# A change to a kernel

A Trainium2 kernel in raw Bass. Each change is traced through the code before it is run; then its result is given, and at the end why.

## The inputs

From the reference program:

~~~python
kernel_name = 'mk_conv_preact_d4_conv_nchw8_r4_adc212'
~~~

The reference program's inputs, by name, type and shape:

~~~text
x: float32 [2, 8, 256, 256]
L0_conv_w1: float32 [8, 256, 1024]
L0_conv_b1: float32 [8, 1024]
L0_conv_w2: float32 [8, 1024, 256]
L0_conv_b2: float32 [8, 256]
L1_conv_weight: float32 [8, 8, 3, 3]
L1_conv_bias: float32 [8]
L2_conv_w1: float32 [8, 256, 1024]
L2_conv_b1: float32 [8, 1024]
L2_conv_w2: float32 [8, 1024, 256]
L2_conv_b2: float32 [8, 256]
L3_conv_w1: float32 [8, 256, 1024]
L3_conv_b1: float32 [8, 1024]
L3_conv_w2: float32 [8, 1024, 256]
L3_conv_b2: float32 [8, 256]
~~~

## The kernel

This version passes the check below. Parts that the changes do not touch are left out, as marked.

~~~python
from contextlib import ExitStack
import concourse.bass as bass
import concourse.mybir as mybir
F32 = mybir.dt.float32
F32R = mybir.dt.float32r
ALU = mybir.AluOpType
ACT = mybir.ActivationFunctionType
AX = mybir.AxisListType
B, C, N, D, H = 2, 8, 256, 256, 1024
PART = 128
DC = D // PART
NC = N // PART
TOK = B * N
HT = H // PART
NPAIR = C // 2
LAYERS = 3
EXPERTS = LAYERS * C
BCOLS = C * HT + C * DC
GN_EPS = 1e-5
RING = 4
GROUPS = 2
SPAN = PART // GROUPS
KS = 3
ROWS = PART // C
OUTR = ROWS - (KS - 1)
NBLK = -(-D // OUTR)
DP = OUTR * (NBLK - 1) + ROWS
NP = N + 2
TILES = -(-NBLK // 2)
CRING, HRING = 4, 3
BEHIND = 3
BANKS = 3
BOTH = tuple(range(B))
HALVED = (C - 1, C)
PASSES = [(E, bs) for E in range(EXPERTS) for bs in (((0,), (1,)) if E in HALVED else (BOTH,))]
UNITS = HT * len(PASSES)
FINAL = len(PASSES) - 1
def pass_of(E, b):
    return next(p for p, (e, bs) in enumerate(PASSES) if e == E and b in bs)
def first_pass(E):
    return pass_of(E, 0)
def last_pass(E):
    return pass_of(E, B - 1)
def unit(p, t):
    return HT * p + t
def halved(p):
    return len(PASSES[p][1]) == 1
def width(p):
    return N * len(PASSES[p][1])
SPLITS = [(p, b) for p, (E, bs) in enumerate(PASSES) for b in bs]
def split_no(p, b):
    return SPLITS.index((p, b))
def evicted_by(p):
    return DC * (p + 1)
PA, PB, PC, PD = (pass_of(E, b) for E in HALVED for b in range(B))
def split_steps():
    at = {}
    for p, b in SPLITS[2:]:
        if p == PD:
            at[unit(PC, 6)] = (p, b)
        elif p != PC:
            at[unit(p - 1, (4 if p == 2 else 2) + 2 * b)] = (p, b)
    return at
AHEAD = 2
def chunk(E, k):
    return (0, 1, 4, 2, 3, 5, 6, 7)[k] if E == 0 else k
def split_by(E, k):
    return 8 * E + [chunk(E, i) for i in range(8)].index(k) + 1
def weight_steps():
    at = {0: [(0, 2)], 1: [(0, 3), (0, 4)], 2: [(0, 5), (0, 6)], 3: [(0, 7)]}
    for E in range(1, EXPERTS):
        p = first_pass(E) - 1
        steps = [unit(p, t) for t in range(HT)]
        if E == 1:
            steps = [3, 4, 4, 5, 5, 6, 7, 7]
        elif E == C:
            steps = [unit(q, t) for q in (PA, PB) for t in (1, 3, 5, 7)]
        elif E == C + 1:
            steps = [unit(PC, 7)] + [unit(PD, t) for t in range(1, 8)]
        for k, u in enumerate(steps):
            at.setdefault(u, []).append((E, k))
    return at
SPLIT_AT = split_steps()
WEIGHTS_AT = weight_steps()
LAST = dict(evict=0, sums=1, aggregate=1, mean=3, eps=5, scale=6)
FIRST = dict(sums=13, aggregate=13, mean=14, eps=15, scale=16, split=17, round=18)
def usual(p):
    return dict(sums=unit(p, 0), aggregate=unit(p, 1), mean=unit(p, 3), variance=unit(p, 5), eps=unit(p, 6),
                scale=unit(p, 7))
JOBS = [
    (0, BOTH, -1, {}),
    (2, BOTH, -1, dict(sums=8, aggregate=8, mean=9, variance=10, eps=10, scale=11)),
    (4, BOTH, -1, usual(2)),
    (0, BOTH, 0, usual(3)),
    (6, BOTH, -1, usual(4)),
    (2, BOTH, 0, usual(5)),
    (4, BOTH, 0, usual(PA)),
    (6, (0,), 0, dict(early=unit(PA, 6), sums=unit(PB, 2), aggregate=unit(PB, 2), mean=unit(PB, 3),
                      variance=unit(PB, 4), eps=unit(PB, 4), scale=unit(PB, 5))),
    (6, (1,), 0, dict(early=unit(PB, 6))),
    (0, (0,), 0.5, {}),
    (0, (1,), 0.5, dict(sums=unit(PC, 2), aggregate=unit(PC, 2), mean=unit(PC, 4), variance=unit(PC, 5),
                        eps=unit(PC, 5), scale=unit(PC, 5))),
    (2, BOTH, 0.5, usual(PD)),
    (4, BOTH, 0.5, usual(pass_of(10, 0))),
    (6, BOTH, 0.5, usual(pass_of(12, 0))),
    (0, BOTH, 1, usual(pass_of(14, 0))),
    (2, BOTH, 1, usual(pass_of(16, 0))),
    (4, BOTH, 1, usual(pass_of(18, 0))),
    (6, BOTH, 1, usual(pass_of(20, 0))),
]
NJOBS = len(JOBS)
CONV_JOBS = {b: [J for J, (e, bs, of, _) in enumerate(JOBS) if of == 0 and b in bs] for b in range(B)}
LAST_CONV_JOB = {b: max(CONV_JOBS[b]) for b in range(B)}
LAST_JOB = LAST_CONV_JOB[B - 1]
FIRST_JOB = LAST_JOB + 1
def jobs_at(stage, u):
    return [J for J, job in enumerate(JOBS) if job[3].get(stage) == u]
def job_of(E, b):
    f, e = divmod(E, C)
    of = (-1, 0.5, 1)[f]
    return next(J for J, job in enumerate(JOBS) if job[2] == of and job[0] == e - e % 2 and b in job[1])
def halves(J):
    return (0,) if JOBS[J][2] == 0 else (0, 1)
def scaled(J):
    return sum(len(halves(j)) for j in range(J))
def weighed(J):
    return sum(len(job[1]) for job in JOBS[:J])
def rows_back(k):
    d, end = OUTR * k, min(OUTR * (k + 1), D)
    j = 1
    parts = []
    while d < end:
        n = min(end, (d // SPAN + 1) * SPAN) - d
        parts.append((j, n, d // PART, d % PART // SPAN, d % SPAN))
        d, j = d + n, j + n
    return parts
PIECES_BACK = sum(len(rows_back(k)) for k in range(NBLK))
def blocks(q):
    b, i = divmod(q, TILES)
    return b, slice(2 * i, min(2 * i + 2, NBLK))
def tile_width(q):
    b, own = blocks(q)
    return own.stop - own.start
def build(nc, x, w1, b1, w2, b2, cw, cb, out):
    x1_dram = nc.dram_tensor("x1_scratch", (C, DP, TOK), F32, kind="Internal").ap()
    with ExitStack() as ctx:
        def sb(name, shape, dt=F32, where=ctx):
            return where.enter_context(nc.sbuf_tensor(name, shape, dt))
        def bank(name):
            return ctx.enter_context(nc.psum_tensor(name, [PART, 512], F32))
        def sem(name):
            return ctx.enter_context(nc.semaphore(name))
        with ExitStack() as use:
            CN = sb("CN", [PART, CRING, 2, NP], F32, use)
# ... lines 156 to 158 left out
        XT = sb("XT", [PART, DC, C, B, N])
# ... lines 160 to 165 left out
        XN = sb("XN", [PART, DC, B, N])
# ... lines 167 to 171 left out
        gelu_table = sb("gelu_table", [PART, B])
        bias1_rows = sb("bias1_rows", [C * HT, LAYERS, PART])
        bias2_rows = sb("bias2_rows", [LAYERS * C * DC, PART])
        bias2_apart = sb("bias2_apart", [LAYERS * C * DC, PART])
        BT1 = sb("BT1", [PART, LAYERS, C * HT])
        BT2 = sb("BT2", [PART, LAYERS, C, DC])
        BN = sb("BN", [PART, 2, B, 2, 6])
        MV = sb("MV", [PART, B, 2])
        NEG = sb("NEG", [PART, B])
        DM = sb("DM", [PART, B])
        Q = sb("Q", [PART, B])
        VE = sb("VE", [PART, B])
        RS = sb("RS", [PART, B])
        ST = sb("ST", [PART, NJOBS, 2, 2 * B])
        CST = sb("CST", [PART, 2 * B])
# ... lines 187 to 201 left out
        BAND = sb("BAND", [PART, KS, ROWS, C], F32R)
        sb("spare_mid", [PART, 632])
        with ExitStack() as use:
            NAT = sb("NAT", [PART, NPAIR, B, 2, NC, D], F32, use)
        with ExitStack() as use:
            XFIN = sb("XFIN", [PART, 2, DC, B, N], F32, use)
            OUTT = sb("OUTT", [PART, B, NC, D], F32, use)
        XC = sb("XC", [PART, B, NBLK, NP])
        HR = sb("HR", [PART, 2, TOK])
        Hh = sb("Hh", [PART, RING, TOK], F32R)
        Hl = sb("Hl", [PART, RING, TOK], F32R)
        G1 = [bank(f"G1_{i}") for i in range(2)]
        ACC = [[bank(f"ACC_{i}_{m}") for m in range(DC)] for i in range(2)]
        STAT = bank("STAT")
        TR = bank("TR")
        ROT = [ACC[1][0], ACC[1][1], ACC[0][0], ACC[0][1]]
        x_first = [sem(f"x_first{i}") for i in range(2 * B)]
        x_in = [sem(f"x_in{g}") for g in range(1, NPAIR)]
        w1_first = [sem(f"w1_first{hh}") for hh in range(2)]
        w2_first = [sem(f"w2_first{hh}") for hh in range(2)]
        w1_in, w2_in, bias_in, conv_in = sem("w1_in"), sem("w2_in"), sem("bias_in"), sem("conv_in")
        consts, diag_zero = sem("consts"), sem("diag_zero")
        in_tr, in_evac_act, in_evac_dve = sem("in_tr"), sem("in_evac_act"), sem("in_evac_dve")
        bias_moved, bias_tr, bias1_t, bias2_t = sem("bias_moved"), sem("bias_tr"), sem("bias1_t"), sem("bias2_t")
        bn_done, mv_done, mean_mm, dm_done = sem("bn_done"), sem("mv_done"), sem("mean_mm"), sem("dm_done")
        q_done, var_mm, ve_done, rs_done, st_done = (sem("q_done"), sem("var_mm"), sem("ve_done"), sem("rs_done"),
                                                     sem("st_done"))
        whi, wlo = sem("whi"), sem("wlo")
        xn_done, xhi, xlo = sem("xn_done"), sem("xhi"), sem("xlo")
        g1_done, gelu_done, hhi, hlo, g2_done = (sem("g1_done"), sem("gelu_done"), sem("hhi"), sem("hlo"),
                                                 sem("g2_done"))
        evicted = sem("evicted")
        prep = sem("prep")
        x1_out, xc_in = sem("x1_out"), sem("xc_in")
        x1_last = [sem(f"x1_last{b}") for b in range(B)]
        xc_last = [sem(f"xc_last{b}") for b in range(B)]
        cst_done, pads = sem("cst_done"), sem("pads")
        cn_done, chi, clo, conv_mm, cadded = (sem("cn_done"), sem("chi"), sem("clo"), sem("conv_mm"), sem("cadded"))
        mean_fixed = sem("mean_fixed")
        x2_in = [sem(f"x2_in{b}") for b in range(B)]
        out_tr, out_evac = sem("out_tr"), sem("out_evac")
        final_in, final_done, final_dve = sem("final_in"), sem("final_done"), sem("final_dve")
        out_st = [sem(f"out_st{b}") for b in range(B)]
        block = ctx.enter_context(nc.Block())
        def wait(eng, s, value):
            if value > 0:
                eng.wait_ge(s, value)
        def acc(p, m):
            return ACC[p % 2][m][:, 0:width(p)]
        def conv_bank(q):
            return (ACC[PC % 2] + [TR])[q % BANKS]
        def w1_loaded(E):
            return 16 * min(E, C - 1) + 16 * GROUPS * max(E + 1 - C, 0)
        def w2_columns(w, E):
            return w.rearrange("p t (c g i) -> p (t c) g i", c=DC, g=GROUPS)
        def w2_stored(w, E):
            if E < C or E == EXPERTS - 1:
                return w2_columns(w, E)
            return w.rearrange("p t (c i g) -> p (t c) g i", c=DC, g=GROUPS)
        def bank_of(i):
            return ROT[i % 4] if i < 8 else TR
        def evacuated(i):
            return (in_evac_dve, i // 2 - 2) if i % 2 == 0 else (in_evac_act, i // 2 + 3)
        def same_slot(p):
            E, bs = PASSES[p]
            return [pass_of(E - 2, b) for b in bs] if E >= 2 else []
        @block.sync
        def _(sp):
            def load_x(g):
                for b in range(B):
                    sp.dma_start(NAT[:, g, b], x[b, 2 * g:2 * g + 2].rearrange("e (c p) d -> p e c d", p=PART)
                                 ).then_inc(x_in[g - 1], 16)
            def load_w1(E):
                f, e = divmod(E, C)
                wait(sp, wlo, split_by(E - 1, 3) if E else 0)
                if f == 0:
                    sp.dma_start(W1raw[:], w1[f][e].rearrange("(c p) h -> p c h", p=PART)).then_inc(w1_in, 16)
                    return
                for g in range(GROUPS):
                    sp.dma_start(W1raw[g:PART:GROUPS], w1[f][e].rearrange("(c g i) h -> g i c h", g=GROUPS, i=SPAN)[g]
                                 ).then_inc(w1_in, 16)
            def load_w2(E):
                f, e = divmod(E, C)
                wait(sp, wlo, 8 * E)
                sp.dma_start(W2raw[:], w2[f][e].rearrange("(t p) d -> p t d", p=PART)).then_inc(w2_in, 16)
            for i in range(2 * B):
                e, b = divmod(i, B)
                sp.dma_start(NAT[:, 0, b, e], x[b, e].rearrange("(c p) d -> p c d", p=PART)).then_inc(x_first[i], 16)
            for hh in range(2):
                sp.dma_start(W1raw[:, :, 512 * hh:512 * hh + 512],
                             w1[0][0][:, 512 * hh:512 * hh + 512].rearrange("(c p) h -> p c h", p=PART)
                             ).then_inc(w1_first[hh], 16)
                if hh == 0:
                    load_x(1)
                sp.dma_start(W2raw[:, HT // 2 * hh:HT // 2 * (hh + 1)],
                             w2[0][0][H // 2 * hh:H // 2 * (hh + 1)].rearrange("(t p) d -> p t d", p=PART)
                             ).then_inc(w2_first[hh], 16)
            for g in (2, 3):
                load_x(g)
            load_w1(1)
            load_w2(1)
            for i in range(C):
                sp.dma_start(conv_rep[i:PART:C], cw[:, i].rearrange("o a b -> o (a b)").unsqueeze(0)
                             .broadcast_to([ROWS, C, KS * KS])).then_inc(conv_in, 16)
            sp.dma_start(conv_out[:], cw.rearrange("o i a b -> o (i a b)").unsqueeze(0)
                         .broadcast_to([ROWS, C, C * KS * KS])).then_inc(conv_in, 16)
            sp.dma_start(conv_bias[:], cb.unsqueeze(0).broadcast_to([PART, C])).then_inc(conv_in, 16)
            def store_x1(e, bs, done):
                sp.wait_ge(evicted, evicted_by(pass_of(e, bs[-1])))
                cols = slice(bs[0] * N, (bs[-1] + 1) * N)
                rows = x1_dram[e, :, cols].rearrange("r (b n) -> r b n", n=N)
                for i, b in enumerate(bs):
                    sp.dma_start(rows[1:D + 1, i].rearrange("(c p) n -> p c n", p=PART), XT[:, :, e, b]
                                 ).then_inc(done, 16)
                    sp.dma_start(rows[D + 1:DP, i], XT[PART - 1:PART, DC - 1, e, b].unsqueeze(1)
                                 .broadcast_to([1, DP - D - 1, N])).then_inc(done, 16)
                sp.dma_start(rows[0:1], XT[0:1, 0, e, bs[0]:bs[-1] + 1]).then_inc(done, 16)
            def load_xc(e, bs, stored, value, done):
                if e == 0:
                    sp.wait_ge(in_tr, B * C)
                sp.wait_ge(stored, value)
                for b in bs:
                    first = x1_dram[e, 0:ROWS, b * N:(b + 1) * N]
                    windows = bass.AP(tensor=first.tensor, offset=first.offset,
                                      ap=[[TOK, ROWS], [OUTR * TOK, NBLK], [1, N]])
                    sp.dma_start(XC[e:PART:C, b, :, 1:N + 1], windows).then_inc(done, 16)
            def give_back(q):
                b, own = blocks(q)
                sp.wait_ge(cadded, q + 1)
                for j, n, c, g, i in rows_back(own.start):
                    sp.dma_start(XT[GROUPS * i + g:GROUPS * (i + n):GROUPS, c, :, b],
                                 XC[j * C:(j + n) * C, b, own.start, 1:N + 1]).then_inc(x2_in[b], 16)
            for E in range(2, C + 1):
                if E >= 3:
                    store_x1(E - 3, BOTH, x1_out)
                load_w1(E)
                if E >= 3:
                    load_xc(E - 3, BOTH, x1_out, 80 * (E - 2), xc_in)
                load_w2(E)
            store_x1(C - 2, BOTH, x1_out)
            load_xc(C - 2, BOTH, x1_out, 80 * (C - 1), xc_in)
            for b in range(B):
                store_x1(C - 1, (b,), x1_last[b])
                load_xc(C - 1, (b,), x1_last[b], 48, xc_last[b])
            for q in range(B * TILES):
                give_back(q)
            load_w1(C + 1)
            load_w2(C + 1)
            for E in range(C + 2, 2 * C):
                load_w1(E)
                load_w2(E)
            def store_out(e, b, n):
                if e == C - 1 and b == B - 1:
                    sp.wait_ge(final_dve, 1)
                else:
                    sp.wait_ge(out_evac, 2 * n - 1 + b)
                sp.dma_start(out[b, e].rearrange("(c p) d -> p c d", p=PART), OUTT[:, b]).then_inc(out_st[b], 16)
            for e in range(C):
                load_w1(2 * C + e)
                if e >= 3:
                    store_out(e - 3, 0, e - 2)
                load_w2(2 * C + e)
                if e >= 3:
                    store_out(e - 3, 1, e - 2)
# ... lines 366 to 368 left out
            for b in range(B):
                sp.wait_ge(out_st[b], 16 * C)
        @block.gpsimd
        def _(pool):
# ... lines 373 to 388 left out
            def rstd(J):
                bs = JOBS[J][1]
                own = slice(bs[0], bs[-1] + 1)
                pool.wait_ge(ve_done, J + 1)
                nc.gpsimd.tensor_tensor(RS[:, own], VE[:, own], half[:, own], ALU.pow).then_inc(rs_done, 1)
            def double_edges(b):
                pool.wait_ge(xc_in, 16 * B * (C - 1))
                pool.wait_ge(xc_last[b], 16)
                nc.gpsimd.tensor_copy(XC[:, b, :, 0:1], XC[:, b, :, 1:2]).then_inc(pads, 1)
                nc.gpsimd.tensor_copy(XC[:, b, :, NP - 1:NP], XC[:, b, :, N:N + 1]).then_inc(pads, 1)
                pool.wait_ge(pads, 2 + 2 * b)
            def normalise_tile(q):
                b, own = blocks(q)
                if q == 0:
                    pool.wait_ge(prep, 5 + KS + KS * (KS + 2))
                wait(pool, conv_mm, q - CRING + 1)
                nc.gpsimd.tensor_scalar(CN[:, q % CRING, 0:tile_width(q)], XC[:, b, own], CST[:, b:b + 1],
                                        CST[:, B + b:B + b + 1], ALU.mult, ALU.add).then_inc(cn_done, 1)
            for J in range(NJOBS):
                rstd(J)
                if J == 0:
                    pool.wait_ge(bias_in, 16 * 2 * LAYERS)
                    nc.gpsimd.tensor_copy(bias2_apart[:].rearrange("r (i g) -> r g i", g=GROUPS),
                                          bias2_rows[:].rearrange("r (g i) -> r g i", g=GROUPS)).then_inc(bias_moved, 1)
# ... lines 413 to 419 left out
        def _(act):
            def x_evac(i):
                e, b = divmod(i, B)
                act.wait_ge(in_tr, i + 1)
                if i < 4:
                    act.wait_ge(bn_done, i + 1)
                src = bank_of(i)
                nc.scalar.activation(XT[:, :, e, b], src[:].rearrange("p (c n) -> p c n", c=DC), ACT.Copy
                                     ).then_inc(in_evac_act, 1)
            def w_hi(E, k):
                par, free = E % 2, HT * (last_pass(E - 2) + 1) if E >= 2 else 0
                k = chunk(E, k)
                if k < 4:
                    hh, c = divmod(k, DC)
                    if E == 0:
                        act.wait_ge(w1_first[hh], 16)
                    else:
                        act.wait_ge(w1_in, w1_loaded(E))
                    wait(act, g1_done, free)
                    at = slice(hh * 512, hh * 512 + 512)
                    dst, src = W1h[:, par, c, at], W1raw[:, c, at]
                else:
                    if E == 0:
                        act.wait_ge(w2_first[(k - 4) // 2], 16)
                    else:
                        act.wait_ge(w2_in, 16 * E)
                    wait(act, g2_done, free)
                    at = slice(2 * (k - 4), 2 * (k - 4) + 2)
                    dst, src = w2_stored(W2h[:, par, at], E), w2_columns(W2raw[:, at], E)
                nc.scalar.activation(dst, src, ACT.Copy).then_inc(whi, 1)
            def x_hi(p, b):
                E = PASSES[p][0]
                par = E % 2
                act.wait_ge(xn_done, split_no(p, b) + 1)
                if E >= 2:
                    act.wait_ge(g1_done, HT * (pass_of(E - 2, b) + 1))
                nc.scalar.activation(Xh[:, par, :, b], XN[:, :, b], ACT.Copy).then_inc(xhi, 1)
# ... lines 457 to 470 left out
            def conv_high(q):
                b, own = blocks(q)
                w = tile_width(q)
                if q == 0:
                    act.wait_ge(prep, 5 + KS + KS * (KS + 2))
                if q % TILES == 0:
                    act.wait_ge(pads, 2 + 2 * b)
                    act.wait_ge(cst_done, 2 + 2 * b)
                wait(act, conv_mm, q - HRING + 1)
                nc.scalar.activation(Ch[:, q % HRING, 0:w], XC[:, b, own], ACT.Identity, bias=CST[:, B + b:B + b + 1],
                                     scale=CST[:, b:b + 1]).then_inc(chi, 1)
            def give_back(q):
                b, own = blocks(q)
                if own.stop - own.start < 2:
                    return
                act.wait_ge(cadded, q + 1)
                for j, n, c, g, i in rows_back(own.stop - 1):
                    nc.scalar.dma_start(XT[GROUPS * i + g:GROUPS * (i + n):GROUPS, c, :, b],
                                        XC[j * C:(j + n) * C, b, own.stop - 1, 1:N + 1]).then_inc(x2_in[b], 16)
            def out_evac_step(E, b):
                n = E - 2 * C
                act.wait_ge(out_tr, 2 * n + b + 1)
                wait(act, out_st[b], 16 * n)
                nc.scalar.activation(OUTT[:, b].rearrange("p r (c g i) -> p (r c) g i", c=DC, g=GROUPS),
                                     TR[:].rearrange("p (a i g) -> p a g i", i=SPAN, g=GROUPS), ACT.Copy
                                     ).then_inc(out_evac, 1)
            for f in range(LAYERS):
                nc.scalar.dma_start(bias1_rows[:, f, :], b1[f].rearrange("e (t p) -> (e t) p", p=PART)
                                    ).then_inc(bias_in, 16)
# ... lines 500 to 503 left out
            for i in range(4):
                x_evac(i)
            for k in range(2):
                w_hi(0, k)
            for b in range(B):
                x_hi(0, b)
            act.wait_ge(bias_tr, LAYERS + 2)
            nc.scalar.activation(BT1[:], TR[:, 0:LAYERS * C * HT].rearrange("p (f c) -> p f c", f=LAYERS), ACT.Copy
                                 ).then_inc(bias1_t, 1)
            for i in (4, 6):
                x_evac(i)
            act.wait_ge(bias1_t, 1)
            for u in range(UNITS):
                p, t = divmod(u, HT)
                E = PASSES[p][0]
                if u == unit(PC, 0):
                    for q in range(B * TILES):
                        conv_high(q)
                        if q >= BEHIND:
                            give_back(q - BEHIND)
                        if q == FIRST["round"]:
                            x_hi(PC, 0)
                    for q in range(B * TILES - BEHIND, B * TILES):
                        give_back(q)
                gelu(u)
                for weight in WEIGHTS_AT.get(u, ()):
                    w_hi(*weight)
                if u in SPLIT_AT:
                    x_hi(*SPLIT_AT[u])
                if E == 1 and t % 2 == 0:
                    x_evac(8 + t)
                if E > 2 * C and t in (5, 7):
                    out_evac_step(E - 1, (t - 5) // 2)
            act.wait_ge(final_done, 1)
            act.wait_ge(out_st[0], 16 * (C - 1))
            nc.scalar.activation(OUTT[:, 0].rearrange("p r d -> p (r d)"), ACC[FINAL % 2][0][:], ACT.Copy
                                 ).then_inc(out_evac, 1)
        @block.vector
        def _(dve):
            def x_evac(i):
                e, b = divmod(i, B)
                dve.wait_ge(in_tr, i + 1)
                nc.vector.tensor_copy(XT[:, :, e, b], bank_of(i)[:].rearrange("p (c n) -> p c n", c=DC)
                                      ).then_inc(in_evac_dve, 1)
            def sums(J, channels=(0, 1)):
                e, bs, of, steps = JOBS[J]
                for b in bs:
                    for i in channels:
                        if of == 0:
                            dve.wait_ge(evicted, evicted_by(pass_of(e + i, b)))
                        elif of == 0.5:
                            dve.wait_ge(x2_in[b], 16 * PIECES_BACK)
                        elif of == 1:
                            dve.wait_ge(evicted, evicted_by(pass_of(C + e + i, b)))
                        nc.vector.bn_stats(BN[:, J % 2, b, i], XT[:, :, e + i, b]).then_inc(bn_done, 1)
                if of == 0.5:
                    dve.wait_ge(bn_done, 2 * (weighed(J) + len(bs)))
                    for i in channels:
                        at = BN[:, J % 2, bs[0]:bs[-1] + 1, i, 1:5:3]
                        nc.vector.tensor_scalar(at, at, conv_bias[:, e + i:e + i + 1], None, ALU.add
                                                ).then_inc(mean_fixed, 1)
            def aggregate(J):
                bs = JOBS[J][1]
                dve.wait_ge(bn_done, 2 * (weighed(J) + len(bs)))
                if JOBS[J][2] == 0.5:
                    dve.wait_ge(mean_fixed, 2 * (J - FIRST_JOB + 1))
                for b in bs:
                    nc.vector.bn_aggr(MV[:, b], BN[:, J % 2, b].rearrange("p i s -> p (i s)")).then_inc(mv_done, 1)
            def deviate(J):
                bs = JOBS[J][1]
                own = slice(bs[0], bs[-1] + 1)
                dve.wait_ge(mean_mm, J + 1)
                nc.vector.tensor_scalar(NEG[:, own], STAT[:, own], -1.0, None, ALU.mult)
                nc.vector.tensor_tensor(DM[:, own], MV[:, own, 0], STAT[:, own], ALU.subtract).then_inc(dm_done, 1)
                dve.wait_ge(dm_done, J + 1)
                for b in bs:
                    nc.vector.scalar_tensor_tensor(Q[:, b:b + 1], DM[:, b:b + 1], DM[:, b:b + 1], MV[:, b, 1:2],
                                                   ALU.mult, ALU.add).then_inc(q_done, 1)
            def add_eps(J):
                bs = JOBS[J][1]
                dve.wait_ge(var_mm, J + 1)
                nc.vector.tensor_scalar(VE[:, bs[0]:bs[-1] + 1], STAT[:, B + bs[0]:B + bs[-1] + 1], GN_EPS, None,
                                        ALU.add).then_inc(ve_done, 1)
            def scale_shift(J, only=None):
                e, bs, of, _ = JOBS[J]
                own, shift = slice(bs[0], bs[-1] + 1), slice(B + bs[0], B + bs[-1] + 1)
                dve.wait_ge(rs_done, J + 1)
                for i in halves(J) if only is None else (only,):
                    nc.vector.tensor_copy(ST[:, J, i, own], RS[:, own])
                    bias = conv_bias[:, e + i:e + i + 1] if of == 0.5 else 0.0
                    nc.vector.scalar_tensor_tensor(ST[:, J, i, shift], NEG[:, own], bias, RS[:, own],
                                                   ALU.add, ALU.mult).then_inc(st_done, 1)
            def w_lo(E, k):
# ... lines 597 to 599 left out
                if k < 4:
                    hh, c = divmod(k, DC)
                    at = slice(hh * 512, hh * 512 + 512)
                    dst, src, high = W1l[:, par, c, at], W1raw[:, c, at], W1h[:, par, c, at]
                else:
                    at = slice(2 * (k - 4), 2 * (k - 4) + 2)
                    dst, high = w2_stored(W2l[:, par, at], E), w2_stored(W2h[:, par, at], E)
                    src = w2_columns(W2raw[:, at], E)
                nc.vector.tensor_tensor(dst, src, high.bitcast(F32), ALU.subtract).then_inc(wlo, 1)
            def norm(p, b):
                E = PASSES[p][0]
                J = job_of(E, b)
                dve.wait_ge(st_done, scaled(J) + E % 2 + 1)
                nc.vector.tensor_scalar(XN[:, :, b], XT[:, :, E % C, b], ST[:, J, E % 2, b:b + 1],
                                        ST[:, J, E % 2, B + b:B + b + 1], ALU.mult, ALU.add).then_inc(xn_done, 1)
            def x_lo(p, b):
                par = PASSES[p][0] % 2
                dve.wait_ge(xhi, split_no(p, b) + 1)
                nc.vector.tensor_tensor(Xl[:, par, :, b], XN[:, :, b],
                                        Xh[:, par, :, b].bitcast(F32), ALU.subtract).then_inc(xlo, 1)
            def h_lo(u):
                n = width(u // HT)
                dve.wait_ge(hhi, u + 1)
                nc.vector.tensor_tensor(Hl[:, u % RING, 0:n], HR[:, u % 2, 0:n],
                                        Hh[:, u % RING, 0:n].bitcast(F32), ALU.subtract).then_inc(hlo, 1)
# ... lines 625 to 637 left out
            def add_final_bias():
                e = C - 1
                for m in range(DC):
                    at = XT[:, m, e]
                    nc.vector.tensor_scalar(at, at, BT2[:, LAYERS - 1, e, m:m + 1], None, ALU.add).then_inc(final_in, 1)
            def to_partitions(b):
                dve.wait_ge(st_done, scaled(LAST_CONV_JOB[b] + 1))
                for g, J in enumerate(CONV_JOBS[b]):
                    nc.vector.tensor_scalar(of_group[:, g, :], ST[:, J, 0, b:2 * B:B], group[:, g:g + 1], None, ALU.mult
                                            ).then_inc(cst_done, 1) if g == NPAIR - 1 else (
                        nc.vector.tensor_scalar(of_group[:, g, :], ST[:, J, 0, b:2 * B:B], group[:, g:g + 1], None,
                                                ALU.mult))
                dve.wait_ge(cst_done, 2 * b + 1)
                nc.vector.tensor_reduce(CST[:, b:2 * B:B], of_group[:].rearrange("p g s -> p s g"), AX.X, ALU.add
                                        ).then_inc(cst_done, 1)
            def signs_and_means():
                dve.wait_ge(conv_in, 16 * (C + 2))
                dve.wait_ge(consts, 4 + KS)
                nc.vector.tensor_scalar(conv_neg[:], conv_rep[:], 0.0, None, ALU.is_lt).then_inc(prep, 1)
                nc.vector.scalar_tensor_tensor(conv_abs[:], conv_out[:], -1.0, conv_out[:], ALU.mult, ALU.max,
                                               accum_out=conv_sum[:]).then_inc(prep, 1)
                for kw in range(KS):
                    nc.vector.tensor_reduce(mask[:, kw], diag[:, kw].rearrange("p c j -> p j c"), AX.X, ALU.add
                                            ).then_inc(prep, 1)
                nc.vector.tensor_reduce(group[:], member[:].rearrange("p g i j -> p g (i j)"), AX.X, ALU.add
                                        ).then_inc(prep, 1)
                dve.wait_ge(prep, 3 + KS)
                nc.vector.scalar_tensor_tensor(conv_sign[:], conv_rep[:], 0.0, conv_neg[:], ALU.is_gt, ALU.subtract
                                               ).then_inc(prep, 1)
                nc.vector.tensor_scalar(conv_mean[:], conv_sum[:], 1.0 / (C * KS * KS), None, ALU.mult
                                        ).then_inc(prep, 1)
            def bias_of_next():
                at = BT2[:, 1]
                nc.vector.tensor_tensor(at, at, conv_bias[:].unsqueeze(2).broadcast_to([PART, C, DC]), ALU.add)
# ... lines 672 to 684 left out
            def conv_low(q):
                w = tile_width(q)
                dve.wait_ge(chi, q + 1)
                dve.wait_ge(cn_done, q + 1)
                nc.vector.tensor_tensor(Cl[:, q % CRING, 0:w], CN[:, q % CRING, 0:w],
                                        Ch[:, q % HRING, 0:w].bitcast(F32), ALU.subtract).then_inc(clo, 1)
            def conv_add(q):
                b, own = blocks(q)
                w = tile_width(q)
                dve.wait_ge(conv_mm, q + 1)
                at = XC[:, b, own, 1:N + 1]
                nc.vector.scalar_tensor_tensor(at, conv_bank(q)[:, 0:w * N].rearrange("p (k n) -> p k n", k=w),
                                               conv_mean[:, 0:1], at, ALU.mult, ALU.add).then_inc(cadded, 1)
# ... lines 698 to 724 left out
            for i in range(4):
                e, b = divmod(i, B)
                dve.wait_ge(in_tr, i + 1)
                nc.vector.bn_stats(BN[:, 0, b, e], ROT[i][:]).then_inc(bn_done, 1)
            aggregate(0)
            deviate(0)
# ... lines 731 to 740 left out
            for i in (5, 7):
                x_evac(i)
            dve.wait_ge(bias1_t, 1)
            n = C * DC
            for f in range(LAYERS):
                at = LAYERS * C * HT + (f if f == 0 else LAYERS + f) * n
                nc.vector.tensor_copy(BT2[:, f], TR[:, at:at + n].rearrange("p (e m) -> p e m", e=C)).then_inc(bias2_t, 1)
            dve.wait_ge(bias2_t, LAYERS)
            for u in range(UNITS):
                p, t = divmod(u, HT)
                E = PASSES[p][0]
                for J in jobs_at("aggregate", u):
                    if JOBS[J][3]["sums"] != u:
                        aggregate(J)
                if u == unit(PC, 0):
                    conv_low(0)
                    for q in range(B * TILES):
# ... lines 758 to 760 left out
                        beside_tile(q)
                if t == 2 and p > 0 and p != PC:
                    evict(p - 1)
                for J in jobs_at("sums", u):
# ... lines 765 to 770 left out
                for J in range(NJOBS):
                    e, bs, of, steps = JOBS[J]
                    if steps.get("early") == u:
                        sums(J, (0,))
                    if steps.get("sums") == u and "early" not in steps:
                        if u == 8:
                            for i in (7, 8):
                                dve.wait_ge(*evacuated(i))
                        sums(J)
                        if steps["aggregate"] == u:
                            aggregate(J)
                    if steps.get("mean") == u:
                        deviate(J)
                    if steps.get("eps") == u:
                        add_eps(J)
                    if steps.get("scale") == u:
                        scale_shift(J)
                        for b in range(B):
                            if J == LAST_CONV_JOB[b]:
                                to_partitions(b)
                if u + 1 in SPLIT_AT:
                    norm(*SPLIT_AT[u + 1])
                if u in SPLIT_AT:
                    x_lo(*SPLIT_AT[u])
                if u == unit(FINAL - 1, 6):
                    add_final_bias()
                if E == 1 and t % 2 == 1:
                    x_evac(8 + t)
                if E == 1 and t == 6:
                    signs_and_means()
                    bias_of_next()
                if E == 2 and t in (2, 4, 6):
                    band(t // 2 - 1)
            dve.wait_ge(final_done, B)
            dve.wait_ge(out_st[B - 1], 16 * (C - 1))
            nc.vector.tensor_copy(OUTT[:, B - 1].rearrange("p r d -> p (r d)"), ACC[FINAL % 2][B - 1][:]
                                  ).then_inc(final_dve, 1)
        @block.tensor
        def _(pe):
            def x_transpose(i):
                e, b = divmod(i, B)
                if i < 2 * B:
                    pe.wait_ge(x_first[i], 16)
                elif i % (2 * B) == 0:
                    pe.wait_ge(x_in[e // 2 - 1], 32)
                if 4 <= i < 8:
                    pe.wait_ge(in_evac_act, i - 3)
                if i == 8:
                    pe.wait_ge(bias1_t, 1)
                    pe.wait_ge(bias2_t, LAYERS)
                if i > 8:
                    pe.wait_ge(*evacuated(i))
                dst = bank_of(i)
                for c in range(DC):
                    for r in range(NC):
                        at = c * N + r * PART
                        ins = nc.tensor.transpose(dst[:, at:at + PART],
                                                  NAT[:, e // 2, b, e % 2, r, c * PART:(c + 1) * PART], ident[:])
                ins.then_inc(in_tr, 1)
            def stay_busy(n):
                for _ in range(n):
                    nc.tensor.matmul(G1[1][:, 0:PART], ident[:], ones_mean[:], start=True, stop=True)
            def mean_over_partitions(J):
                bs = JOBS[J][1]
                pe.wait_ge(mv_done, weighed(J) + len(bs))
                wait(pe, ve_done, J)
                nc.tensor.matmul(STAT[:, bs[0]:bs[-1] + 1], ones_mean[:], MV[:, bs[0]:bs[-1] + 1, 0], start=True,
                                 stop=True).then_inc(mean_mm, 1)
            def variance_over_partitions(J):
                bs = JOBS[J][1]
                pe.wait_ge(q_done, weighed(J) + len(bs))
                nc.tensor.matmul(STAT[:, B + bs[0]:B + bs[-1] + 1], ones_mean[:], Q[:, bs[0]:bs[-1] + 1], start=True,
                                 stop=True).then_inc(var_mm, 1)
            def g1(u):
                p, t = divmod(u, HT)
                E, bs = PASSES[p]
                par, n = E % 2, width(p)
# ... lines 848 to 856 left out
                for i, (w, xx, c) in enumerate(parts):
                    if t == 0 and i == 2 * DC:
                        pe.wait_ge(xlo, split_no(p, bs[-1]) + 1)
                    rhs = xx[:, par, c, bs[0]:bs[-1] + 1].rearrange("p b n -> p (b n)")
                    ins = nc.tensor.matmul(G1[u % 2][:, 0:n], w[:, par, c, col], rhs,
                                           start=i == 0, stop=i == len(parts) - 1)
                ins.then_inc(g1_done, 1)
            def g2(u):
                p, t = divmod(u, HT)
                E, par, n = PASSES[p][0], PASSES[p][0] % 2, width(p)
                pe.wait_ge(hhi, u + 1)
                if t % 2 == 0:
                    pe.wait_ge(wlo, split_by(E, 4 + t // 2))
                if t == 0:
                    wait(pe, evicted, evicted_by(p - 2))
                    if p == 0:
                        for i in (7, 8):
                            pe.wait_ge(*evacuated(i))
                    if p == PC:
                        pe.wait_ge(cadded, B * TILES)
# ... lines 877 to 882 left out
                for m in range(DC):
                    col = slice(m * PART, (m + 1) * PART)
                    ins = nc.tensor.matmul(acc(p, m), W2h[:, par, t, col], low, start=False, stop=t == HT - 1)
                ins.then_inc(g2_done, 1)
            def final_residual(b):
                if b == 0:
                    pe.wait_ge(final_in, DC)
                    pe.wait_ge(evicted, evicted_by(FINAL - 2))
                for r in range(NC):
                    for c in range(DC):
                        at = r * D + c * PART
                        nc.tensor.matmul(ACC[FINAL % 2][b][:, at:at + PART].rearrange("p (g i) -> p i g", g=GROUPS),
                                         XT[:, c, C - 1, b, r * PART:(r + 1) * PART], ident[:],
                                         start=r == 0 and c == 0, stop=False, is_transpose=True)
            def final_g2(u):
# ... lines 898 to 903 left out
                for b in range(B):
# ... lines 905 to 910 left out
                    if t == HT - 1:
                        ins.then_inc(final_done, 1)
                if t < HT - 1:
                    ins.then_inc(g2_done, 1)
            def conv_tile(q):
                w = tile_width(q)
# ... lines 917 to 922 left out
                for i, (xx, ring, kh) in enumerate(parts):
                    if i == KS:
                        pe.wait_ge(clo, q + 1)
                    ins = nc.tensor.matmul(conv_bank(q)[:, 0:w * N].rearrange("p (k n) -> p k n", k=w),
                                           BAND[:, kh].rearrange("p j o -> p (j o)"),
                                           xx[:, q % ring, 0:w, kh:kh + N], start=i == 0, stop=i == len(parts) - 1)
                ins.then_inc(conv_mm, 1)
            def out_transpose(E, b):
                n = E - 2 * C
                pe.wait_ge(evicted, evicted_by(len(PASSES) - EXPERTS + E))
                wait(pe, out_evac, 2 * n + b)
                for r in range(NC):
                    for c in range(DC):
                        at = r * D + c * PART
                        ins = nc.tensor.transpose(TR[:, at:at + PART], XFIN[:, E % 2, c, b, r * PART:(r + 1) * PART],
                                                  ident[:])
                ins.then_inc(out_tr, 1)
            pe.wait_ge(consts, 3)
            stay_busy(5)
            for i in range(4):
                x_transpose(i)
            stay_busy(5)
            mean_over_partitions(0)
            stay_busy(3)
            variance_over_partitions(0)
            stay_busy(5)
            pe.wait_ge(bias_in, 16 * 2 * LAYERS)
            for f in range(LAYERS):
                nc.tensor.transpose(TR[:, f * C * HT:(f + 1) * C * HT], bias1_rows[:, f, :],
                                    ident[0:C * HT, 0:C * HT]).then_inc(bias_tr, 1)
            n = LAYERS * C * DC
            pe.wait_ge(bias_moved, 1)
            for i, rows in enumerate((bias2_rows, bias2_apart)):
                at = LAYERS * C * HT + i * n
                nc.tensor.transpose(TR[:, at:at + n], rows[:], ident[0:n, 0:n]).then_inc(bias_tr, 1)
            for i in range(4, 8):
                x_transpose(i)
            for u in range(UNITS):
                p, t = divmod(u, HT)
                E = PASSES[p][0]
                if u == unit(PC, 0):
# ... lines 964 to 972 left out
                        if q == FIRST["mean"]:
                            mean_over_partitions(FIRST_JOB)
                        if q == FIRST["mean"] + 1:
                            variance_over_partitions(FIRST_JOB)
                g1(u)
                if p == FINAL and t >= 2:
                    final_g2(u - 2)
                elif u >= 2 and not (p == PC and t < 2):
                    g2(u - 2)
                if p == FINAL and t < B:
                    final_residual(t)
                for J in jobs_at("mean", u):
                    mean_over_partitions(J)
                for J in jobs_at("variance", u):
                    variance_over_partitions(J)
                if E == 1:
                    x_transpose(8 + t)
                if E > 2 * C and t in (4, 6):
                    out_transpose(E - 1, t // 2 - 2)
            for u in (UNITS - 2, UNITS - 1):
                final_g2(u)
_INS = {"x": (B, C, N, D)}
for _l in ("L0", "L2", "L3"):
    _INS.update({f"{_l}_conv_w1": (C, D, H), f"{_l}_conv_b1": (C, H), f"{_l}_conv_w2": (C, H, D),
                 f"{_l}_conv_b2": (C, D)})
_INS.update({"L1_conv_weight": (C, C, KS, KS), "L1_conv_bias": (C,)})
def kernel(**inputs):
    import numpy as np
    import concourse.bacc as bacc
    from concourse.bass_utils import run_bass_kernel_spmd
    nc = bacc.Bacc("TRN2", target_bir_lowering=False, num_devices=1, dynamic_dma_scratch_size=1024)
    arrays, t = {}, {}
    for name, shape in _INS.items():
        arrays[f"in_{name}"] = np.ascontiguousarray(inputs[name])
        t[name] = nc.dram_tensor(f"in_{name}", shape, F32, kind="ExternalInput").ap()
    out = nc.dram_tensor("out_x", (B, C, N, D), F32, kind="ExternalOutput").ap()
# ... lines 1009 to 1014 left out
~~~

## The check

Each version is built for the chip and then run in the instruction-level simulator with its race detector on. The run must end, and the outputs must be finite and agree with the reference within bounds. A version can fail by a data race, a semaphore race, a deadlock, NaN or inf, wrong values, a read of memory that it has not written, or a refusal by the build. The simulator fills memory that was never written with NaN and refuses most reads of bytes that still belong to an earlier tile.

## Change 1, to the kernel above

~~~diff
--- before.py
+++ after.py
@@ -20,6 +20,8 @@
 RING = 4
 GROUPS = 2
 SPAN = PART // GROUPS
+SQUARE = 32
+NSQ = PART // SQUARE
 KS = 3
 ROWS = PART // C
 OUTR = ROWS - (KS - 1)
@@ -221,6 +223,7 @@
         w2_first = [sem(f"w2_first{hh}") for hh in range(2)]
         w1_in, w2_in, bias_in, conv_in = sem("w1_in"), sem("w2_in"), sem("bias_in"), sem("conv_in")
         consts, diag_zero = sem("consts"), sem("diag_zero")
+        in_turned = sem("in_turned")
         in_tr, in_evac_act, in_evac_dve = sem("in_tr"), sem("in_evac_act"), sem("in_evac_dve")
         bias_moved, bias_tr, bias1_t, bias2_t = sem("bias_moved"), sem("bias_tr"), sem("bias1_t"), sem("bias2_t")
         bn_done, mv_done, mean_mm, dm_done = sem("bn_done"), sem("mv_done"), sem("mean_mm"), sem("dm_done")
@@ -259,7 +262,7 @@
                 return w2_columns(w, E)
             return w.rearrange("p t (c i g) -> p (t c) g i", c=DC, g=GROUPS)
         def bank_of(i):
-            return ROT[i % 4] if i < 8 else TR
+            return ROT[i % 4]
         def evacuated(i):
             return (in_evac_dve, i // 2 - 2) if i % 2 == 0 else (in_evac_act, i // 2 + 3)
         def same_slot(p):
@@ -271,6 +274,15 @@
                 for b in range(B):
                     sp.dma_start(NAT[:, g, b], x[b, 2 * g:2 * g + 2].rearrange("e (c p) d -> p e c d", p=PART)
                                  ).then_inc(x_in[g - 1], 16)
+            def load_squares(g):
+                for e in range(2):
+                    for b in range(B):
+                        for k in range(NSQ):
+                            own = x[b, 2 * g + e, 0, SQUARE * k:SQUARE * (k + 1)]
+                            runs = bass.AP(tensor=own.tensor, offset=own.offset,
+                                           ap=[[N // SQUARE * D, SQUARE], [PART, N // SQUARE * DC], [1, SQUARE]])
+                            sp.dma_start(NAT[SQUARE * k:SQUARE * (k + 1), g, b, e].rearrange("p c d -> p (c d)")
+                                         .rearrange("p (a r) -> p a r", r=SQUARE), runs).then_inc(x_in[g - 1], 16)
             def load_w1(E):
                 f, e = divmod(E, C)
                 wait(sp, wlo, split_by(E - 1, 3) if E else 0)
@@ -296,10 +308,9 @@
                 sp.dma_start(W2raw[:, HT // 2 * hh:HT // 2 * (hh + 1)],
                              w2[0][0][H // 2 * hh:H // 2 * (hh + 1)].rearrange("(t p) d -> p t d", p=PART)
                              ).then_inc(w2_first[hh], 16)
-            for g in (2, 3):
-                load_x(g)
             load_w1(1)
             load_w2(1)
+            load_squares(2)
             for i in range(C):
                 sp.dma_start(conv_rep[i:PART:C], cw[:, i].rearrange("o a b -> o (a b)").unsqueeze(0)
                              .broadcast_to([ROWS, C, KS * KS])).then_inc(conv_in, 16)
@@ -318,7 +329,7 @@
                 sp.dma_start(rows[0:1], XT[0:1, 0, e, bs[0]:bs[-1] + 1]).then_inc(done, 16)
             def load_xc(e, bs, stored, value, done):
                 if e == 0:
-                    sp.wait_ge(in_tr, B * C)
+                    sp.wait_ge(in_turned, B * C // 2)
                 sp.wait_ge(stored, value)
                 for b in bs:
                     first = x1_dram[e, 0:ROWS, b * N:(b + 1) * N]
@@ -331,6 +342,7 @@
                 for j, n, c, g, i in rows_back(own.start):
                     sp.dma_start(XT[GROUPS * i + g:GROUPS * (i + n):GROUPS, c, :, b],
                                  XC[j * C:(j + n) * C, b, own.start, 1:N + 1]).then_inc(x2_in[b], 16)
+            load_squares(3)
             for E in range(2, C + 1):
                 if E >= 3:
                     store_x1(E - 3, BOTH, x1_out)
@@ -530,8 +542,6 @@
                     w_hi(*weight)
                 if u in SPLIT_AT:
                     x_hi(*SPLIT_AT[u])
-                if E == 1 and t % 2 == 0:
-                    x_evac(8 + t)
                 if E > 2 * C and t in (5, 7):
                     out_evac_step(E - 1, (t - 5) // 2)
             act.wait_ge(final_done, 1)
@@ -545,10 +555,20 @@
                 dve.wait_ge(in_tr, i + 1)
                 nc.vector.tensor_copy(XT[:, :, e, b], bank_of(i)[:].rearrange("p (c n) -> p c n", c=DC)
                                       ).then_inc(in_evac_dve, 1)
+            def turn_in(g, i):
+                e, b = divmod(i, B)
+                if i == 0:
+                    dve.wait_ge(x_in[g - 1], 16 * 2 * B * NSQ)
+                src = NAT[:, g, b, e].rearrange("p c d -> p (c d)").rearrange("p (s c r) -> p c s r", c=DC, r=SQUARE)
+                for c in range(DC):
+                    ins = nc.vector.transpose(XT[:, c, 2 * g + e, b].rearrange("p (i s) -> p s i", i=SQUARE), src[:, c])
+                ins.then_inc(in_turned, 1)
             def sums(J, channels=(0, 1)):
                 e, bs, of, steps = JOBS[J]
                 for b in bs:
                     for i in channels:
+                        if of == -1 and e >= 4:
+                            dve.wait_ge(in_turned, 2 * e - 4)
                         if of == 0:
                             dve.wait_ge(evicted, evicted_by(pass_of(e + i, b)))
                         elif of == 0.5:
@@ -794,8 +814,8 @@
                     x_lo(*SPLIT_AT[u])
                 if u == unit(FINAL - 1, 6):
                     add_final_bias()
-                if E == 1 and t % 2 == 1:
-                    x_evac(8 + t)
+                if E in (1, 2) and t % 2 == 1:
+                    turn_in(E + 1, t // 2)
                 if E == 1 and t == 6:
                     signs_and_means()
                     bias_of_next()
@@ -811,15 +831,10 @@
                 e, b = divmod(i, B)
                 if i < 2 * B:
                     pe.wait_ge(x_first[i], 16)
-                elif i % (2 * B) == 0:
-                    pe.wait_ge(x_in[e // 2 - 1], 32)
-                if 4 <= i < 8:
+                elif i == 2 * B:
+                    pe.wait_ge(x_in[0], 32)
+                if i >= 4:
                     pe.wait_ge(in_evac_act, i - 3)
-                if i == 8:
-                    pe.wait_ge(bias1_t, 1)
-                    pe.wait_ge(bias2_t, LAYERS)
-                if i > 8:
-                    pe.wait_ge(*evacuated(i))
                 dst = bank_of(i)
                 for c in range(DC):
                     for r in range(NC):
@@ -985,8 +1000,6 @@
                     mean_over_partitions(J)
                 for J in jobs_at("variance", u):
                     variance_over_partitions(J)
-                if E == 1:
-                    x_transpose(8 + t)
                 if E > 2 * C and t in (4, 6):
                     out_transpose(E - 1, t // 2 - 2)
             for u in (UNITS - 2, UNITS - 1):
~~~

### Trace

1. The diff, hunk by hunk.
   - Constants: `SQUARE = 32`, `NSQ = 4`.
   - New semaphore `in_turned`.
   - `bank_of(i)` now always returns `ROT[i % 4]`; TR is no longer used for input.
   - New `load_squares(g)`: 16 DMAs into `NAT[:, g]`, on `x_in[g - 1]`.
   - SP prologue: `load_x(2)` and `load_x(3)` go; `load_squares(2)` follows `load_w2(1)`.
   - `load_xc` for e == 0 waits `in_turned` at 8 instead of `in_tr` at 16.
   - `load_squares(3)` comes just before SP's loop over E.
   - ACT drops its `x_evac(8 + t)`.
   - DVE gains `turn_in`; `sums` gains an `in_turned` wait for e >= 4; `x_evac(8 + t)` becomes `turn_in(E + 1, t // 2)` in E 1 and 2.
   - PE: `x_transpose` loses its cases for i >= 8, and its call in E == 1 goes.

2. Layout of `load_squares`. For square k, the source AP is `[[2048, 32], [128, 16], [1, 32]]` from column 32k. Partition i and run a = 2s + c give address 2048i + 256s + 128c + r, so row n = 8i + s and column d = 128c + 32k + r. The last address is 31·2048 + 15·128 + 31 + 96 = 65535, inside the 256 × 256 plane. The destination is 32 partitions by 512 elements, in order (s c r), and dim 0 alone steps partitions. Both sides agree.

3. Layout of `turn_in`. `src[:, c]` is [128, 8, 32] over (s, r). With 32 × 32 blocks, output partition 32k + r, block s, column i receives x at n = 8i + s, d = 128c + 32k + r. The output view `"p (i s) -> p s i"` puts it at 8i + s = n. That is what the PE transposes put into XT. Both operands are in SBUF, and the Trainium skill describes the DVE transpose as independent 32 × 32 blocks from SBUF to SBUF, which fits this use. It does not say whether fp32 with a strided output is accepted.

4. Counts. `x_in[1]` and `x_in[2]` each receive 2·2·4 = 16 DMAs × 16 = 256; the wait is `16 * 2 * B * NSQ` = 256, the full total, so no partial count can satisfy it. `x_in[0]` keeps 32 from `load_x(1)`, and i == 4 waits for 32. `in_turned` takes one increment per `turn_in`: four in E = 1 and four in E = 2, giving 8.

5. Evacuation waits. ACT now evacuates 0..3, 4 and 6, so `in_evac_act` ends at 6; DVE evacuates 5 and 7, so `in_evac_dve` ends at 2. In `g2` at p == 0, `evacuated(7)` is (act, 6) and `evacuated(8)` is (dve, 2). Both are reached, and they cover ACC[0] and ACC[1].

6. The removed PE waits on `bias1_t` and `bias2_t` guarded TR. Does the next TR writer overwrite the bias columns too early? The next PE writes are convolution tiles and output transposes. ACT waits `bias1_t` before its loop and DVE waits `bias2_t` before its own; PE later waits `hhi` and `evicted`, incremented after those points. The order holds transitively.

7. Readers of XT for channels 4..7. `sums` with e = 4 waits `in_turned` for 4, which E = 1 provides; e = 6 waits 8, and that job's sums are at unit(4, 0) = 32, after E = 2 in program order. The later `norm` is on DVE behind those sums. Coverage is complete if DVE gets there.

8. NAT and XC share space: NAT is 8192 fp32 per partition, and XC is 2·19·258 = 9804. The `in_turned` wait before the first XC write protects the NAT reads of pairs 2 and 3. Pairs 0 and 1 were read by PE, and DVE saw `in_tr` 8 in `x_evac(7)` beforehand. So there is no overwrite; but the point at which 8 arrives has moved, so the SP queue needs tracing.

9. SP order after the prologue: `load_squares(3)`; E = 2: `load_w1(2)`, `load_w2(2)`; E = 3: `store_x1(0)`, `load_w1(3)`, `load_xc(0)`, `load_w2(3)`. The call `load_xc(0)` holds `sp.wait_ge(in_turned, B * C // 2)`, i.e. 8. Nothing after it is issued by SP until then, so `load_w2(3)` waits on `in_turned` 8.

10. When does `in_turned` reach 8? `turn_in` runs at odd t: E = 1 at u = 9, 11, 13, 15 gives 4; E = 2 at u = 17, 19, 21, 23 gives 5, 6, 7, 8. So DVE must reach the end of u = 23.

11. Is `load_w2(3)` needed before that? `weight_steps` for E = 3 takes `p = first_pass(3) - 1` = 2 and steps unit(2, 0..7) = 16..23, so (3, 4) falls at u = 20. `w_hi(3, 4)` has k = 4, the W2 branch: `act.wait_ge(w2_in, 16 * E)` = 48. `w2_in` gets 16 from each of `load_w2(1)`, `(2)`, `(3)`. Before the third it is 32, so ACT stops at u = 20.

12. Can DVE still run on to u = 23? `SPLIT_AT` for p = 3 gives unit(2, 2) = 18 for b = 0 and unit(2, 4) = 20 for b = 1. On ACT at u = 20 the order is `gelu`, then `w_hi`, then `x_hi(3, 1)`, so that `x_hi` is behind the stopped `w_hi`. On DVE at u = 20, `x_lo(3, 1)` runs `dve.wait_ge(xhi, split_no(p, b) + 1)`; (3, 1) is index 7, so it waits for 8. ACT has incremented `xhi` seven times. DVE therefore stops at u = 20 at the latest, before `turn_in(3, 2)` at u = 21. `in_turned` stands at 6.

13. The cycle: SP waits `in_turned` 8 from DVE; DVE waits `xhi` 8 from ACT; ACT waits `w2_in` 48 from `load_w2(3)`, which SP has not issued. Could the load come from another queue? `load_w2` is defined and called only in the sync block. The body of `w_lo` and DVE lines 765-770 are partly left out, but the cycle uses none of them. In the earlier version the same place waited `in_tr` 16, reached by u = 15, so no such loop existed.

14. Is there an earlier stop? `load_squares(2)` follows `load_w2(1)`, which waits `wlo` 8 from the E = 0 chunks, scheduled by u = 3; `turn_in(2, 0)` at u = 9 is then served. `load_squares(3)` waits on nothing. Nothing printed fails before u = 20.

15. Weighing: data layout, semaphore totals and buffer reuse hold. The three-queue cycle depends on no timing and is met on every schedule. The forecast is a hang in pass 2 around unit 20; the one smaller alternative is a build refusal over the fp32 strided transpose.

Verdict before the run: it deadlocks (chance of passing: 3 in 100).

### Result

The version deadlocked.

~~~text
DeadlockException: Deadlock detected!
simulate(): machine quiescent with 47 timeline(s) still parked — deadlock:
  core 0 I-121: parked on SemWait { wait: SyncWait { sync_type: semaphore, id: 117, ant_name: Some("in_turned"), wait_mode: sem_ge_imm, wait_value: Some(8), wait_reg: None }, receive_overhead_ns: 0 }
  core 0 I-2816: parked on SemWait { wait: SyncWait { sync_type: semaphore, id: 134, ant_name: Some("whi"), wait_mode: sem_ge_imm, wait_value: Some(29), wait_reg: None }, receive_overhead_ns: 7 }
  core 0 I-395: parked on SemWait { wait: SyncWait { sync_type: semaphore, id: 131, ant_name: Some("ve_done"), wait_mode: sem_ge_imm, wait_value: Some(3), wait_reg: None }, receive_overhead_ns: 35 }
[cut]
~~~

## Trying a fix

Step 13 names the fault: I-121 is SP's `in_turned` wait for 8. The `whi` 29 wait matches `split_by(3, 4)`, likely in `w_lo(3, 4)`; `ve_done` 3 is Pool's `rstd(2)`. `load_w2(3)` must precede SP's wait, leaving XC's protection of NAT intact.

~~~diff
--- before.py
+++ after.py
@@ -348,7 +348,7 @@
                     store_x1(E - 3, BOTH, x1_out)
                 load_w1(E)
+                load_w2(E)
                 if E >= 3:
                     load_xc(E - 3, BOTH, x1_out, 80 * (E - 2), xc_in)
-                load_w2(E)
             store_x1(C - 2, BOTH, x1_out)
             load_xc(C - 2, BOTH, x1_out, 80 * (C - 1), xc_in)
~~~

`load_w2(3)` waits only for `wlo` 24, supplied by the units of pass 1, so ACT and DVE can reach u = 23 and `in_turned` 8. `load_w1(4)` is first needed at u = 24. Every `load_xc(e)` still precedes `store_x1(e + 1)`, so the `x1_out` counts hold. The remaining risk is a layout or race fault that the deadlock hid; the printed address arithmetic and waits speak against it. Chance of passing: 88 in 100.

The patched version passed the check.

The run confirms that the swap breaks the cycle and shows no race or layout fault; the patched version was not run on a chip. It cures the fault. "`load_w2(3)` must precede SP's wait" is too strong: turns finished before u = 20 would also do. Only E = 3 needs the swap; for E = 4 to 8 it puts `load_xc` behind the `wlo` wait of `load_w2(E)`, an order that the fault does not call for. That `whi` 29 is `w_lo(3, 4)` rests on left-out lines.

## Why change 1 failed

The rule, from the code: a load may not queue behind a wait whose increment itself depends on that load. Here ACT needs `load_w2(3)` at unit 20, DVE cannot pass unit 20 without ACT, and DVE makes the last increment only at unit 23. The old kernel waited on `in_tr` 16, reached by PE at u = 15, so `load_w2(3)` was free before u = 20. The cycle is of semaphore waits in program order, so a chip would hang too (not run); the Trainium skill's page "Debugging Trainium Hangs" lists unsatisfiable waits as a cause of hangs.

The trace in hindsight. Steps 9 to 12 decided it. Step 13 is false in one link: "DVE waits `xhi` 8" is not the printed wait; the message shows `whi` 29, likely DVE in `w_lo`. Its words "the cycle uses none of them" fail with it, as that wait likely lies in the left-out lines. The `xhi` stop of step 12 would have held DVE at u = 20 anyway. The doubt in steps 3 and 15 about an fp32 strided transpose is settled for build and simulator: the patched version keeps that transpose and passed. ACT's wait on `w2_in` is not among the printed lines of the message; it follows from the code.

To carry over. When a wait on one queue is moved to a semaphore that another engine raises later, list every load queued behind it and check that the increment does not depend on any of them, directly or through another engine.
